# A change to a kernel

A Trainium2 kernel in raw Bass. Each change is traced through the code before it is run; then its result is given, and at the end why.

## The kernel

This version passes the check below. Parts that the changes do not touch are left out, as marked.

~~~python
from contextlib import ExitStack
import numpy as np
import concourse.bass as bass
from concourse import mybir
F32 = mybir.dt.float32
F32R = mybir.dt.float32r
BF16 = mybir.dt.bfloat16
ALU = mybir.AluOpType
ACT = mybir.ActivationFunctionType
AX = mybir.AxisListType
P = 128
NF4 = np.array([-1.0, -0.6961928009986877, -0.5250730514526367, -0.39491748809814453,
                -0.28444138169288635, -0.18477343022823334, -0.09105003625154495, 0.0,
                0.07958029955625534, 0.16093020141124725, 0.24611230194568634,
                0.33791524171829224, 0.44070982933044434, 0.5626170039176941,
                0.7229568362236023, 1.0], dtype=np.float32)
BOUNDS = (NF4[:-1] + NF4[1:]) * np.float32(0.5)
LEVELS = len(BOUNDS)
QBLOCK = 64
EPS = 1e-5
TINY = 1.2e-38
STEEP = float(2.0 ** 64)
def level_bound(i):
    b = BOUNDS[i]
    return float(b if NF4[i + 1] > 0 else np.nextafter(b, np.float32(2.0), dtype=np.float32))
def layer_kernel(nc, x, wq, bq, wk, bk, wv, bv, w1, w2, w3, out):
    B, S, E = x.shape
    T = B * S
    KC = E // P
    H, D = 32, 16
    HID = w1.shape[0]
    NJ = -(-HID // P)
    HLAST = HID - (NJ - 1) * P
    Q4 = 4
    BK, TB = 512, 256
    NBK, NHB = T // BK, T // TB
    TI, GI = TB // Q4, 16
    NG = TI // GI
    GG = NHB * NG
    DV = D + 1
    MV = Q4 * DV
    Q_RUNS = ((0, 3), (0, 2), (0, 1))
    K_RUNS = ((0, 3), (1, 2), (2, 1))
    KS = D * 6
    GROUPS = [range(0, 4), range(4, 8), range(8, NJ)]
    NJG = 4
    STEPS = [(g, b, j) for g in range(len(GROUPS)) for b in range(NBK) for j in GROUPS[g]]
    NS = len(STEPS)
    BLOCK_OF = [g * NBK + b for g, b, _ in STEPS]
    LAST_STEP = [max(s for s in range(NS) if BLOCK_OF[s] == n) for n in range(3 * NBK)]
    FIRST_STEP = [min(s for s in range(NS) if BLOCK_OF[s] == n) for n in range(3 * NBK)]
    def rows_of(j):
        return HLAST if j == NJ - 1 else P
    UNITS = []
    for g, js in enumerate(GROUPS):
        UNITS += [("w", g, j) for j in js] + [("t", g, t) for t in range(2)]
    NU = len(UNITS)
    NU0 = len(GROUPS[0]) + 2
    def valid(g):
        return min(HID, P * (GROUPS[g][-1] + 1)) - P * GROUPS[g][0]
    def even_width(g):
        return -(-valid(g) // QBLOCK) * QBLOCK
    def odd_width(g):
        return -(-(valid(g) + QBLOCK // 2) // QBLOCK) * QBLOCK
    def width(u):
        kind, g, _ = UNITS[u]
        return 2 * E if kind == "w" else even_width(g) + odd_width(g)
    def parts_of(u):
        kind, _, j = UNITS[u]
        return rows_of(j) if kind == "w" else P
    WMAX = max(width(u) for u in range(NU))
    NBMAX = WMAX // QBLOCK
    NY = 3
    xf = x.rearrange("b s e -> (b s) e")
    of = out.rearrange("b s e -> (b s) e")
    w3_pairs = w3.rearrange("(r two) h -> r (two h)", two=2)
    qk_d = nc.dram_tensor("qk_parts", [2, NHB, 3 * E, TB], BF16, kind="Internal").ap()
    v_d = nc.dram_tensor("v_blocks", [NHB, E, TB], F32, kind="Internal").ap()
    x1_d = nc.dram_tensor("x1_parts", [NBK, P, 2, KC, BK], F32, kind="Internal").ap()
    LV_P = [1, 1, 1, 1, 1, 1, 1, 1, 1, 2, 1, 2] * NBK
    LV_P[:4] = [0] * 4
    LV_A = [2] * GG
    LV_F = [(2, 2)] * (8 * NJG) + [(0, 0)] * (NS - 8 * NJG)
    LV_F[:2] = [(0, 2)] * 2
    LV_F[2] = (0, 4)
    LV_F[4:20] = [(2, 3)] * 16
    TURNS = [("w", 0, c) for c in range(KC)] + [("x", 0, c) for c in range(KC)]
    for b in range(NBK):
        if b == 0:
            TURNS += [("w", 1, c) for c in range(KC)] + [("w", 2, c) for c in range(KC)]
        if b + 1 < NBK:
            TURNS += [("x", b + 1, c) for c in range(KC)]
    HEADS = [range(0, 7), range(7, 14), range(14, 21), range(21, 28), range(28, 32)]
    CT_AT = {8 * b + 10: b for b in range(NBK - 1)}
    XT_AT = {8 * b + 13 + k: [("xt", b, 2 * k), ("xt", b, 2 * k + 1)] for b in range(NBK - 1) for k in range(2)}
    for G in range(GG):
        if G in CT_AT:
            TURNS += [("ct", CT_AT[G], k) for k in range(len(HEADS))]
        TURNS += XT_AT.get(G, [])
    TAIL_1 = [("f", 0, s) for s in range(2)]
    TAIL_2 = [("f", u, s) for u in range(1, 3) for s in range(2)]
    TAIL_3 = [("f", u, s) for u in range(3, NU0) for s in range(2)]
    TURNS += TAIL_1 + TAIL_2 + [("ct", NBK - 1, k) for k in range(len(HEADS))] + TAIL_3
    F_TURNS = {0: [("xt", NBK - 1, 0), ("xt", NBK - 1, 1)], 1: [("xt", NBK - 1, 2), ("xt", NBK - 1, 3)]}
    done = 0
    finished = {}
    for at, n in enumerate(LV_P + LV_A + [sum(p) for p in LV_F]):
        done += n
        while len(finished) < NU and done >= LEVELS * (len(finished) + 1):
            finished[len(finished)] = at - len(LV_P) - len(LV_A)
    for u in range(len(finished), NU):
        finished[u] = 8 * NJG
    at = 2
    for u in range(NU0, NU):
        g = UNITS[u][1]
        at = max(at, finished[u] + 1, (g - 2) * NBK * NJG + NBK * NJG + 1 if g == 2 else 0)
        for s in range(2):
            if len(F_TURNS.get(at, [])) >= 2:
                at += 1
            F_TURNS.setdefault(at, []).append(("f", u, s))
    assert done >= LEVELS * NU
    for s in range(NS):
        TURNS += F_TURNS.get(s, [])
    TURN = {key: n for n, key in enumerate(TURNS)}
    HIGH = {key: n for n, key in enumerate(k for k in TURNS if k[0] != "ct")}
    with ExitStack() as both, ExitStack() as proj, ExitStack() as att:
        def sb(name, shape, dt, stack=both):
            return stack.enter_context(nc.sbuf_tensor(name, shape, dt))
        def sem(name):
            return both.enter_context(nc.semaphore(name))
        def bank(name, n):
            return both.enter_context(nc.psum_tensor(name, [P, n, 512], F32))
        ident = sb("ident", [P, P], F32)
        bias = sb("bias", [P, 3, KC], F32)
        bound_b = sb("bound_b", [P, LEVELS], F32)
        half_neg = sb("half_neg", [P, Q4], F32)
        st6 = sb("st6", [P, Q4, 6], F32)
        mv = sb("mv", [P, Q4, 2], F32)
        ve = sb("ve", [P, Q4], F32)
        rstd = sb("rstd", [P, Q4], F32)
        nmr = sb("nmr", [P, Q4], F32)
        crec = sb("crec", [P, 2, 7 * Q4], F32)
        smax = sb("smax", [P, 2, GI], F32)
        nf_max = sb("nf_max", [P, 2, NBMAX], F32)
        nf_den = sb("nf_den", [P, NBMAX], F32)
        nf_rec = sb("nf_rec", [P, NBMAX], F32)
        part = sb("part", [P, T // P, E], F32)
        nf_w = sb("nf_w", [P, 2, WMAX], F32)
        nf_acc = sb("nf_acc", [P, 2, WMAX], F32)
        nf_y = sb("nf_y", [P, NY, WMAX], F32)
        w_hl = [sb(f"w_hl{i}", [P, 2, KC, E], F32R, proj) for i in range(3)]
        x_hl = [sb(f"x_hl{i}", [P, 2, KC, BK], F32R, proj) for i in range(2)]
        qk_p = sb("qk_p", [P, 3, 3, BK], BF16, proj)
        qk_r = sb("qk_r", [P, 3, BK], F32, proj)
        v_t = sb("v_t", [P, 2, BK], F32, proj)
        gap = sb("gap", [P, 256], F32, proj)
        wst = sb("wst", [P, 2, KC, E], F32, proj)
        gap2 = sb("gap2", [P, 256], F32, proj)
        dq0 = sb("dq0", [P, 2 * E * len(GROUPS[0]) + 2 * (even_width(0) + odd_width(0))], F32, proj)
        proj.close()
        st_0 = [sb(n, [KS, H, TB], BF16, att) for n in ("q_st0", "k_st0")]
        st_1 = [sb(n, [KS, H, TB], BF16, att) for n in ("q_st1", "k_st1")]
        stacks = (st_0, st_1)
        ctx = sb("ctx", [MV, H, P], F32, att)
        prob = sb("prob", [P, 2, GI, H], F32, att)
        probT = sb("probT", [P, 2, GI, H], F32, att)
        y_tmp = sb("y_tmp", [P, 2, 7 * Q4 * D], F32, att)
        gap3 = sb("gap3", [P, 128], F32, att)
        x1_st = sb("x1_st", [P, 2, 2, BK], F32R, att)
        v_bd = sb("v_bd", [P, MV, TI], F32, att)
        att.close()
        f1_a = [sb(n, [P, 2, KC, NJG * P], F32R) for n in ("f1_ha", "f1_la")]
        f3_a = [sb(n, [P, NJG, E], F32R) for n in ("f3_ha", "f3_la")]
        x1_hl = [sb(f"x1_hl{i}", [P, 2, KC, BK], F32R) for i in range(2)]
        hid_hl = sb("hid_hl", [P, 2, 2, BK], F32R)
        silu = sb("silu", [P, 2, BK], F32)
        f1_b = [sb(n, [P, 2, KC, NJG * P], F32R) for n in ("f1_hb", "f1_lb")]
        f3_b = [sb(n, [P, NJG, E], F32R) for n in ("f3_hb", "f3_lb")]
        f1, f3 = (f1_a, f1_b), (f3_a, f3_b)
        ps_t = bank("ps_t", 2)
        ps_s = bank("ps_s", 2)
        ps_p = bank("ps_p", 4)
        s_ident = sem("s_ident")
        s_const = sem("s_const")
        s_vzero = sem("s_vzero")
        s_x = [sem(f"s_xin{b}") for b in range(NBK)]
        s_w = [sem(f"s_win{i}") for i in range(3)]
        s_bias = sem("s_bias")
        s_tr = sem("s_tr")
        s_th = sem("s_th")
        s_tl = sem("s_tl")
        s_proj = sem("s_proj")
        s_qh = sem("s_qh")
        s_qr = sem("s_qr")
        s_qm = sem("s_qm")
        s_ql = sem("s_ql")
        s_vev = sem("s_vev")
        s_stq = [sem(f"s_stq{i}") for i in range(3)]
        s_stv = [sem(f"s_stv{i}") for i in range(2)]
        s_ldq = [sem(f"s_ldq{i}") for i in range(2)]
        s_ldk = [sem(f"s_ldk{i}") for i in range(2)]
        s_ldv = sem("s_ldv")
        s_score = sem("s_score")
        s_smax = sem("s_smax")
        s_ssub = sem("s_ssub")
        s_exp = sem("s_exp")
        s_probT = sem("s_probT")
        s_pv = sem("s_pv")
        s_ctx = sem("s_ctx")
        s_crec = sem("s_crec")
        s_y = sem("s_y")
        s_bn = sem("s_bn")
        s_mv = sem("s_mv")
        s_ve = sem("s_ve")
        s_rstd = sem("s_rstd")
        s_nmr = sem("s_nmr")
        s_x1 = sem("s_x1")
        s_stx = [sem(f"s_stx{i}") for i in range(2)]
        s_nld = [sem(f"s_nld{i}") for i in range(2)]
        s_nmax = sem("s_nmax")
        s_nden = sem("s_nden")
        s_nrec = sem("s_nrec")
        s_nnorm = sem("s_nnorm")
        s_ny = sem("s_ny")
        s_nacc = sem("s_nacc")
        s_dq = sem("s_dq")
        s_ldx = [sem(f"s_ldx{i}") for i in range(2)]
        s_gate = sem("s_gate")
        s_up = sem("s_up")
# ... lines 230 to 243 left out
        def wait(eng, s, value):
            if value > 0:
                eng.wait_ge(s, value)
        def of_slot(n, slot, slots):
            return (n - slot + slots - 1) // slots
        def parts_stored(eng, tiles):
            for r in range(3):
                wait(eng, s_stq[r], 32 * of_slot(tiles, r, 3))
        def values_stored(eng, tiles):
            for r in range(2):
                wait(eng, s_stv[r], 16 * of_slot(tiles, r, 2))
        def x1_stored(eng, b):
            for r in range(2):
                eng.wait_ge(s_stx[r], 16 * 2 * (b + 1))
        def slot_of(i, part):
            return part if i == 0 else 2 - part
        def psum_free(eng, tau):
            b, k = divmod(tau, 3 * KC)
            if k < 2 * KC:
                eng.wait_ge(s_qr, 2 * KC * b + k + 1)
            else:
                eng.wait_ge(s_vev, KC * b + k - 2 * KC + 1)
        def down_over(eng, step):
            n = BLOCK_OF[step]
            if step == LAST_STEP[n]:
                eng.wait_ge(s_sum, Q4 * (n + 1))
            else:
                eng.wait_ge(s_down, step + 1 - n)
        def blocks(t):
            return t.rearrange("p (b k) -> p b k", k=QBLOCK)
        def dequantised(u):
            kind, g, k = UNITS[u]
            if u >= NU0:
                return nf_acc[0:parts_of(u), u % 2, 0:width(u)]
            at = 2 * E * k if kind == "w" else 2 * E * len(GROUPS[0]) + width(u) * k
            return dq0[:, at:at + width(u)]
        def turn_bank(key):
            return ps_t[:, TURN[key] % 2]
        def turn_shape(key):
# ... lines 283 to 291 left out
            src = src.rearrange("h (j r p) -> h j r p", j=2, r=2)[0:rows, 0:n]
            dst = [t[0:rows, 2 * s:2 * s + n, TB * k:TB * k + TB].rearrange("h j (p r) -> h j r p", r=2)
                   for t in f3[g % 2]]
            if n == 1:
                src, dst = src[:, 0], [d[:, 0] for d in dst]
            return src, dst
        def cols(b, e=None):
            return slice(Q4 * b, Q4 * b + Q4)
        block = both.enter_context(nc.Block())
        @block.sync
        def _(sp):
            loaded = [0]
            def load_x(b):
                for e in range(2):
                    sp.dma_start(part[TI * e:TI * e + TI, cols(b)],
                                 xf[BK * b + TB * e:BK * b + TB * e + TB, :].rearrange("(q i) f -> i q f", q=Q4)
                                 ).then_inc(s_x[b], 16)
            def load_w(i):
                if i == 2:
                    sp.wait_ge(s_tr, TURN[("w", 0, KC - 1)] + 1)
                w = (wq, wk, wv)[i].rearrange("(h m q) e -> q h m e", m=KC, q=Q4)
                for q in range(Q4):
                    sp.dma_start(wst[32 * q:32 * q + 32, i % 2], w[q]).then_inc(s_w[i], 16)
# ... lines 315 to 317 left out
                    return
                loaded[0] += 1
                kind, g, k = UNITS[u]
                wait(sp, s_ny, LEVELS * (u - 1))
                if kind == "w":
                    for w in range(2):
                        sp.dma_start(nf_w[0:parts_of(u), u % 2, E * w:E * w + E],
                                     (w1, w2)[w][P * k:P * k + parts_of(u), :]).then_inc(s_nld[u % 2], 16)
                else:
                    rows = w3_pairs[P * k:P * k + P]
                    first, n, odd = P * GROUPS[g][0], even_width(g), odd_width(g)
                    sp.dma_start(nf_w[:, u % 2, 0:n], rows[:, first:first + n]).then_inc(s_nld[u % 2], 16)
                    first += HID - QBLOCK // 2
                    sp.dma_start(nf_w[:, u % 2, n:n + odd], rows[:, first:first + odd]).then_inc(s_nld[u % 2], 16)
            def levels(n, state=[0]):
                state[0] += n
                while loaded[0] < NU and state[0] >= LEVELS * (loaded[0] - 1):
                    load_unit()
            def load_stack(i, hb):
                stack, runs, s_ld = stacks[hb % 2][i], (Q_RUNS, K_RUNS)[i], (s_ldq, s_ldk)[i][hb % 2]
                row = 0
                for first, n in runs:
                    sp.dma_start(stack[row:row + D * n].rearrange("r h t -> r (h t)"),
                                 qk_d[i, hb, first * E:(first + n) * E].rearrange("(r h) t -> r (h t)", h=H)
                                 ).then_inc(s_ld, 16)
                    row += D * n
            def load_v(hb):
                for q in range(Q4):
                    sp.dma_start(v_bd[32 * q:32 * q + 32, DV * q:DV * q + D],
                                 v_d[hb].rearrange("(d t) s -> t d s", d=D)[:, :, TI * q:TI * q + TI]
                                 ).then_inc(s_ldv, 16)
            load_x(0)
            load_w(0)
            load_unit()
            load_w(1)
            for i, v in enumerate((bq, bk, bv)):
                for q in range(Q4):
                    sp.dma_start(bias[32 * q:32 * q + 32, i, :], v.rearrange("(h m q) -> q h m", m=KC, q=Q4)[q],
                                 allow_slow_non_contiguous=True).then_inc(s_bias, 16)
            load_unit()
            load_w(2)
            for b in range(1, NBK):
                load_x(b)
            for tau in range(3 * KC * NBK + 1):
                b, k = divmod(tau - 1, 3 * KC)
                if tau and k < 2 * KC:
                    i, m = divmod(k, KC)
                    n = 2 * KC * b + k
                    sp.wait_ge(s_ql, n + 1)
                    for e in range(2):
                        sp.dma_start(qk_d[i, 2 * b + e].rearrange("(a f) t -> f a t", a=3)[P * m:P * m + P],
                                     qk_p[:, n % 3, :, TB * e:TB * e + TB]).then_inc(s_stq[n % 3], 16)
                elif tau:
                    m = k - 2 * KC
                    n = KC * b + m
                    sp.wait_ge(s_vev, n + 1)
                    sp.dma_start(v_d[2 * b:2 * b + 2, P * m:P * m + P].rearrange("e f t -> f e t"),
                                 v_t[:, n % 2].rearrange("p (e t) -> p e t", e=2)).then_inc(s_stv[n % 2], 16)
                if tau < len(LV_P):
                    levels(LV_P[tau])
                if tau == 3 * KC * NBK - 4:
                    sp.wait_ge(s_proj, tau)
                    parts_stored(sp, 2 * KC)
                    load_stack(0, 0)
                    load_stack(1, 0)
            values_stored(sp, KC)
            sp.wait_ge(s_vzero, 1 + Q4)
            load_v(0)
            sp.wait_ge(s_proj, 3 * KC * NBK)
            load_stack(0, 1)
            load_stack(1, 1)
            for G in range(GG):
                hb, g = divmod(G, NG)
                levels(LV_A[G])
                if g == 1 and hb:
                    sp.wait_ge(s_pv, NG * hb)
                    values_stored(sp, KC * (hb // 2 + 1))
                    load_v(hb)
                if g == 3 and hb + 2 < NHB:
                    sp.wait_ge(s_score, NG * hb + NG)
                    parts_stored(sp, 2 * KC * ((hb + 2) // 2 + 1))
                    load_stack(0, hb + 2)
                    load_stack(1, hb + 2)
                for key in XT_AT.get(G, []):
                    _, b, c = key
                    sp.wait_ge(s_tl, TURN[key] + 1)
                    sp.dma_start(x1_d[b, :, :, c], x1_st[:, c % 2].bitcast(F32)).then_inc(s_stx[c % 2], 16)
            def load_x1(n):
                if n == 0:
                    sp.wait_ge(s_score, GG)
                elif n == 1:
                    sp.wait_ge(s_tr, TURN[("ct", NBK - 1, len(HEADS) - 1)] + 1)
                else:
                    sp.wait_ge(s_up, LAST_STEP[n - 2] + 1)
                x1_stored(sp, n % NBK)
                sp.dma_start(x1_hl[n % 2][:].bitcast(F32), x1_d[n % NBK]).then_inc(s_ldx[n % 2], 16)
            def store_out(b, q):
                sp.wait_ge(s_o, Q4 * b + q + 1)
                for e in range(2):
                    t0 = BK * b + TB * e + TI * q
                    sp.dma_start(of[t0:t0 + TI, :], part[TI * e:TI * e + TI, Q4 * b + q]).then_inc(s_out, 16)
            load_x1(0)
            load_x1(1)
            for s in range(NS):
                g, b, j = STEPS[s]
                levels(sum(LV_F[s]))
                for key in F_TURNS.get(s, []):
                    if key[0] == "xt":
                        _, bb, c = key
                        sp.wait_ge(s_tl, TURN[key] + 1)
                        sp.dma_start(x1_d[bb, :, :, c], x1_st[:, c % 2].bitcast(F32)).then_inc(s_stx[c % 2], 16)
                n = BLOCK_OF[s]
                if s == LAST_STEP[n] and n + 2 < 3 * NBK:
                    load_x1(n + 2)
                if g == 2 and b and s == FIRST_STEP[n] + 1:
                    for q in range(Q4):
                        store_out(b - 1, q)
            for q in range(Q4):
                store_out(NBK - 1, q)
            sp.wait_ge(s_out, 16 * 2 * Q4 * NBK)
        @block.gpsimd
        def _(pool):
            pool.memset(ident[:], 0.0).then_inc(s_ident, 1)
            pool.wait_ge(s_ident, 1)
            pool.affine_select(out=ident[:], in_=ident[:], compare_op=ALU.not_equal, fill=1.0, base=0,
                               pattern=[[-1, P]], channel_multiplier=1).then_inc(s_ident, 1)
            for i in range(LEVELS):
                pool.memset(bound_b[:, i:i + 1], -level_bound(i) * STEEP).then_inc(s_const, 1)
            pool.memset(half_neg[:], -0.5).then_inc(s_const, 1)
            pool.wait_ge(s_tr, TURN[("w", 2, KC - 1)] + 1)
            pool.memset(v_bd[:], 0.0).then_inc(s_vzero, 1)
            pool.wait_ge(s_vzero, 1)
            for q in range(Q4):
                pool.memset(v_bd[32 * q:32 * q + 32, DV * q + D], 1.0).then_inc(s_vzero, 1)
            for b in range(NBK):
                pool.wait_ge(s_ve, b + 1)
                pool.wait_ge(s_const, LEVELS + 1)
                pool.tensor_tensor(rstd[:], ve[:], half_neg[:], ALU.pow).then_inc(s_rstd, 1)
            for n in range(Q4 * NBK):
                q = n % Q4
                pool.wait_ge(s_ve2, n + 1)
                wait(pool, s_o, n - Q4 + 1)
                pool.tensor_tensor(rstd[:, q:q + 1], ve[:, q:q + 1], half_neg[:, 0:1], ALU.pow).then_inc(s_rstd2, 1)
        @block.scalar
        def _(act):
            level = [0]
            def steep(n):
                for at in range(level[0], min(level[0] + n, LEVELS * NU)):
                    u, i = divmod(at, LEVELS)
                    p, w = parts_of(u), width(u)
                    if i == 0:
                        act.wait_ge(s_nnorm, u + 1)
                    wait(act, s_nacc, at - NY + 1)
                    act.activation(nf_y[0:p, at % NY, 0:w], nf_w[0:p, u % 2, 0:w], ACT.Identity,
                                   bias=bound_b[0:p, i:i + 1], scale=STEEP).then_inc(s_ny, 1)
                level[0] = min(level[0] + n, LEVELS * NU)
            def high(key):
                act.wait_ge(s_tr, TURN[key] + 1)
                kind, k, c = key
                if kind == "w":
                    dst, src = w_hl[k][:, 0, c], turn_bank(key)
                elif kind == "x":
                    if k >= 2:
                        act.wait_ge(s_proj, 3 * KC * (k - 1))
                    dst, src = x_hl[k % 2][:, 0, c], turn_bank(key)
                elif kind == "xt":
                    wait(act, s_stx[c % 2], 16 * (2 * k + c // 2))
                    dst, src = x1_st[:, c % 2, 0], turn_bank(key)
                else:
                    src, dst = turn_shape(key)
                    dst = dst[0]
                    g = UNITS[k][1]
                    if g == 0:
                        act.wait_ge(s_score, GG)
                    elif g == 1:
                        x1_stored(act, NBK - 1)
                    else:
                        down_over(act, NBK * NJG - 1)
                act.activation(dst, src, ACT.Copy).then_inc(s_th, 1)
            def part_high(n):
                b, k = divmod(n, 2 * KC)
                i, m = divmod(k, KC)
                tau = 3 * KC * b + k
                act.wait_ge(s_proj, tau + 1)
                wait(act, s_stq[n % 3], 32 * (n // 3))
                act.activation(qk_p[:, n % 3, slot_of(i, 0)], ps_p[:, tau % 3], ACT.Identity,
                               bias=bias[:, i, m:m + 1]).then_inc(s_qh, 1)
            def part_middle(n):
                i = n % (2 * KC) // KC
                act.wait_ge(s_qr, n + 1)
                act.activation(qk_p[:, n % 3, slot_of(i, 1)], qk_r[:, n % 3], ACT.Copy).then_inc(s_qm, 1)
            def value(n):
                b, m = divmod(n, KC)
                tau = 3 * KC * b + 2 * KC + m
                act.wait_ge(s_proj, tau + 1)
                wait(act, s_stv[n % 2], 16 * (n // 2))
                act.activation(v_t[:, n % 2], ps_p[:, tau % 3], ACT.Identity, bias=bias[:, 2, m:m + 1]
                               ).then_inc(s_vev, 1)
            def exp(G):
                act.wait_ge(s_ssub, G + 1)
                act.activation(prob[:, G % 2], prob[:, G % 2], ACT.Exp, scale=1.0 / float(np.sqrt(np.float32(D)))
                               ).then_inc(s_exp, 1)
            def context(G):
                hb, g = divmod(G, NG)
                b, e = divmod(hb, 2)
                act.wait_ge(s_pv, G + 1)
                if e == 0 and g == 0 and b:
                    act.wait_ge(s_tr, TURN[("ct", b - 1, len(HEADS) - 1)] + 1)
                at = TI * e + GI * g
                act.activation(ctx[:, :, at:at + GI],
                               ps_p[0:MV, (3, 0)[G % 2]].rearrange("p (i h) -> p h i", h=H), ACT.Copy
                               ).then_inc(s_ctx, 1)
            def norm_1(b):
                act.wait_ge(s_nmr, b + 1)
                for q in range(Q4):
                    t = part[:, Q4 * b + q]
                    act.activation(t, t, ACT.Identity, bias=nmr[:, q:q + 1], scale=rstd[:, q:q + 1]
                                   ).then_inc(s_x1, 1)
            def norm_2(b, q):
                act.wait_ge(s_nmr2, Q4 * b + q + 1)
                t = part[:, Q4 * b + q]
                act.activation(t, t, ACT.Identity, bias=nmr[:, q:q + 1], scale=rstd[:, q:q + 1]).then_inc(s_o, 1)
            act.wait_ge(s_const, LEVELS + 1)
            for c in range(KC):
                high(("w", 0, c))
            for c in range(KC):
                high(("x", 0, c))
            act.wait_ge(s_bias, 16 * 3 * Q4)
            for tau in range(3 * KC * NBK):
                b, k = divmod(tau, 3 * KC)
                i, m = divmod(k, KC)
                if b == 0 and i < 2:
                    high(("w", i + 1, m))
                elif b + 1 < NBK and i == 2:
# ... lines 552 to 557 left out
                else:
                    if m == 0:
                        part_middle(2 * KC * b + 2 * KC - 1)
                    value(KC * b + m)
                steep(LV_P[tau])
            for G in range(GG):
                if G >= 3:
# ... lines 565 to 580 left out
            for s in range(NS):
# ... lines 582 to 590 left out
                if s >= 2:
                    down_over(act, s - 2)
                act.activation(hid_hl[0:rows, s % 2, 0], silu[0:rows, s % 2], ACT.Copy).then_inc(s_hh, 1)
                for key in F_TURNS.get(s, []):
                    high(key)
# ... lines 596 to 602 left out
        def _(pe):
            def three(dst, wh, wl, rh, rl, start, stop):
                pe.matmul(dst, wh, rh, start=start, stop=False)
                pe.matmul(dst, wh, rl, start=False, stop=False)
                return pe.matmul(dst, wl, rh, start=False, stop=stop)
            def turn(key):
# ... lines 609 to 629 left out
                else:
# ... lines 631 to 639 left out
                    else:
                        for a, j in enumerate(GROUPS[g][2 * s:2 * s + 2]):
                            for r, first in enumerate((0, even_width(g) + QBLOCK // 2)):
                                first += P * (2 * s + a)
                                t = pe.transpose(dst[0:rows_of(j), TB * a + P * r:TB * a + P * r + P],
                                                 src[:, first:first + rows_of(j)], ident[:])
                t.then_inc(s_tr, 1)
            def project(tau):
                b, k = divmod(tau, 3 * KC)
                i, m = divmod(k, KC)
                if tau >= 3:
                    psum_free(pe, tau - 3)
                if k == 0:
                    pe.wait_ge(s_th, HIGH[("x", b, KC - 1)] + 1)
# ... lines 654 to 658 left out
                for c in range(KC):
                    t = three(ps_p[:, tau % 3], w[:, 0, c, m * P:(m + 1) * P], w[:, 1, c, m * P:(m + 1) * P],
                              xx[:, 0, c], xx[:, 1, c], c == 0, c == KC - 1)
                t.then_inc(s_proj, 1)
            def scores(G):
                hb, g = divmod(G, NG)
# ... lines 665 to 675 left out
            def values(G):
                hb, g = divmod(G, NG)
                if G == 1:
                    pe.wait_ge(s_vev, KC * NBK)
                if g == 0:
                    pe.wait_ge(s_ldv, 16 * Q4 * (hb + 1))
                pe.wait_ge(s_probT, G + 1)
                wait(pe, s_ctx, G - 1)
                for i in range(GI):
                    t = pe.matmul(ps_p[0:MV, (3, 0)[G % 2], i * H:(i + 1) * H], v_bd[:, :, g * GI + i],
                                  probT[:, G % 2, i], start=True, stop=True)
                t.then_inc(s_pv, 1)
# ... lines 688 to 706 left out
            def down(s):
# ... lines 708 to 718 left out
                for q in range(Q4):
                    if s == FIRST_STEP[n]:
                        wait(pe, s_drain, Q4 * (n - 1) + q + 1)
                    hh, hl = (hid_hl[0:rows, s % 2, a, q * P:(q + 1) * P] for a in range(2))
                    t = three(ps_p[:, q], hh, hl, fh, fl, s == FIRST_STEP[n], s == LAST_STEP[n])
                    if s == LAST_STEP[n]:
                        t.then_inc(s_sum, 1)
# ... lines 726 to 730 left out
            for c in range(KC):
                turn(("x", 0, c))
            for tau in range(3 * KC * NBK):
                b, k = divmod(tau, 3 * KC)
                i, m = divmod(k, KC)
                if b == 0 and i < 2:
                    turn(("w", i + 1, m))
                elif b + 1 < NBK and i == 2:
                    turn(("x", b + 1, m))
                project(tau)
            for G in range(GG):
                scores(G)
# ... lines 743 to 767 left out
        def _(dve):
            level = [0]
            def biggest(u):
                p, w = parts_of(u), width(u)
                dve.wait_ge(s_nld[u % 2], 32 * (u // 2 + 1))
                dve.tensor_reduce(nf_max[0:p, u % 2, 0:w // QBLOCK], blocks(nf_w[0:p, u % 2, 0:w]), AX.X, ALU.max,
                                  apply_absolute_value=True).then_inc(s_nmax, 1)
            def denominator(u):
                p, nb = parts_of(u), width(u) // QBLOCK
                dve.wait_ge(s_nmax, u + 1)
                dve.tensor_scalar(nf_den[0:p, 0:nb], nf_max[0:p, u % 2, 0:nb], TINY, None, ALU.max
                                  ).then_inc(s_nden, 1)
            def reciprocal(u):
                p, nb = parts_of(u), width(u) // QBLOCK
                dve.wait_ge(s_nden, u + 1)
                dve.reciprocal(nf_rec[0:p, 0:nb], nf_den[0:p, 0:nb]).then_inc(s_nrec, 1)
            def normalise(u):
                p, w = parts_of(u), width(u)
                dve.wait_ge(s_nrec, u + 1)
                v = blocks(nf_w[0:p, u % 2, 0:w])
                dve.tensor_tensor(v, v, nf_rec[0:p, 0:w // QBLOCK].unsqueeze(2).to_broadcast(
                    [p, w // QBLOCK, QBLOCK]), ALU.mult).then_inc(s_nnorm, 1)
            def scale(u):
                p, w = parts_of(u), width(u)
                dve.wait_ge(s_nacc, LEVELS * (u + 1))
                dve.tensor_tensor(blocks(dequantised(u)), blocks(nf_acc[0:p, u % 2, 0:w]),
                                  nf_max[0:p, u % 2, 0:w // QBLOCK].unsqueeze(2).to_broadcast(
                                      [p, w // QBLOCK, QBLOCK]), ALU.mult).then_inc(s_dq, 1)
            BEFORE = {9: biggest, 10: denominator, 11: reciprocal, 12: normalise}
            def lift(n):
                for at in range(level[0], min(level[0] + n, LEVELS * NU)):
                    u, i = divmod(at, LEVELS)
                    p, w = parts_of(u), width(u)
                    acc, y = nf_acc[0:p, u % 2, 0:w], nf_y[0:p, at % NY, 0:w]
                    dve.wait_ge(s_ny, at + 1)
                    if i == 0:
                        if u - 2 >= NU0:
                            dve.wait_ge(s_tr, TURN[("f", u - 2, 1)] + 1)
                        dve.tensor_scalar(acc, y, float(NF4[1]), float(NF4[0]), ALU.min, ALU.max
                                          ).then_inc(s_nacc, 1)
                    else:
                        dve.wait_ge(s_nacc, at)
                        dve.scalar_tensor_tensor(out=acc, in0=y, scalar=float(NF4[i + 1]), in1=acc,
                                                 op0=ALU.min, op1=ALU.max).then_inc(s_nacc, 1)
                    if i in BEFORE and u + 1 < NU:
                        BEFORE[i](u + 1)
                    if i == LEVELS - 1:
                        scale(u)
                level[0] = min(level[0] + n, LEVELS * NU)
            def low(key):
                dve.wait_ge(s_th, HIGH[key] + 1)
                kind, k, c = key
                src = turn_bank(key)
                if kind == "w":
                    hi, lo = w_hl[k][:, 0, c], w_hl[k][:, 1, c]
                elif kind == "x":
                    hi, lo = x_hl[k % 2][:, 0, c], x_hl[k % 2][:, 1, c]
                elif kind == "xt":
                    hi, lo = x1_st[:, c % 2, 0], x1_st[:, c % 2, 1]
                else:
                    src, (hi, lo) = turn_shape(key)
                dve.tensor_tensor(lo, src, hi.bitcast(F32), ALU.subtract).then_inc(s_tl, 1)
            def part_rest(n):
                b, k = divmod(n, 2 * KC)
                i, m = divmod(k, KC)
                dve.wait_ge(s_qh, n + 1)
                dve.scalar_tensor_tensor(out=qk_r[:, n % 3], in0=ps_p[:, (3 * KC * b + k) % 3],
                                         scalar=bias[:, i, m:m + 1], in1=qk_p[:, n % 3, slot_of(i, 0)],
                                         op0=ALU.add, op1=ALU.subtract).then_inc(s_qr, 1)
            def part_low(n):
                i = n % (2 * KC) // KC
                dve.wait_ge(s_qm, n + 1)
                dve.tensor_tensor(qk_p[:, n % 3, slot_of(i, 2)], qk_r[:, n % 3], qk_p[:, n % 3, slot_of(i, 1)],
                                  ALU.subtract).then_inc(s_ql, 1)
            def scores_of(G):
                return ps_s[:, G % 2].rearrange("p (i t) -> p i t", t=H)
            def highest(G):
                dve.wait_ge(s_score, G + 1)
                dve.tensor_reduce(smax[:, G % 2], scores_of(G), AX.X, ALU.max).then_inc(s_smax, 1)
            def shift(G):
                dve.wait_ge(s_smax, G + 1)
                dve.tensor_tensor(prob[:, G % 2], scores_of(G), smax[:, G % 2].unsqueeze(2).to_broadcast([P, GI, H]),
                                  ALU.subtract).then_inc(s_ssub, 1)
            def swap(G):
                dve.wait_ge(s_exp, G + 1)
                wait(dve, s_pv, G - 1)
                dve.transpose(probT[:, G % 2].rearrange("p i h -> p (i h)"),
                              prob[:, G % 2].rearrange("p i h -> p (i h)")).then_inc(s_probT, 1)
            def add_context(b):
                for k, hs in enumerate(HEADS):
                    key = ("ct", b, k)
                    n, h = len(HEADS) * b + k, len(hs)
                    dve.wait_ge(s_tr, TURN[key] + 1)
                    src = turn_bank(key)[:, 0:h * MV].rearrange("p (h q d) -> p h q d", q=Q4, d=DV)
                    rec = crec[:, k % 2, 0:h * Q4].rearrange("p (h q) -> p h q", q=Q4)
                    dve.reciprocal(rec, src[:, :, :, D]).then_inc(s_crec, 1)
                    dve.wait_ge(s_crec, n + 1)
                    tmp = y_tmp[:, k % 2, 0:h * Q4 * D].rearrange("p (h q d) -> p h q d", q=Q4, d=D)
                    dve.tensor_tensor(tmp, src[:, :, :, 0:D], rec.unsqueeze(3).to_broadcast([P, h, Q4, D]), ALU.mult
                                      ).then_inc(s_tl, 1)
                    dve.wait_ge(s_tl, TURN[key] + 1)
                    y = part[:, cols(b), D * hs[0]:D * (hs[-1] + 1)].rearrange("p q (h d) -> p h q d", d=D)
                    dve.tensor_tensor(y, y, tmp, ALU.add).then_inc(s_y, 1)
            def moments(b):
                dve.wait_ge(s_y, len(HEADS) * (b + 1))
                for q in range(Q4):
                    dve.bn_stats(st6[:, q], part[:, Q4 * b + q]).then_inc(s_bn, 1)
                for q in range(Q4):
                    dve.wait_ge(s_bn, Q4 * b + q + 1)
                    dve.bn_aggr(mv[:, q], st6[:, q]).then_inc(s_mv, 1)
                dve.wait_ge(s_mv, Q4 * (b + 1))
                dve.tensor_scalar(ve[:], mv[:, :, 1], EPS, None, ALU.add).then_inc(s_ve, 1)
            def mean_shift(b):
                dve.wait_ge(s_rstd, b + 1)
                dve.scalar_tensor_tensor(out=nmr[:], in0=mv[:, :, 0], scalar=-1.0, in1=rstd[:],
                                         op0=ALU.mult, op1=ALU.mult).then_inc(s_nmr, 1)
            for c in range(KC):
                low(("w", 0, c))
            for c in range(KC):
                low(("x", 0, c))
            for step in (biggest, denominator, reciprocal, normalise):
                step(0)
            dve.wait_ge(s_bias, 16 * 3 * Q4)
            for tau in range(3 * KC * NBK):
                b, k = divmod(tau, 3 * KC)
                i, m = divmod(k, KC)
                if b == 0 and i < 2:
                    low(("w", i + 1, m))
                elif b + 1 < NBK and i == 2:
                    low(("x", b + 1, m))
                if i < 2:
                    n = 2 * KC * b + k
                    part_rest(n)
                    if k:
                        part_low(n - 1)
                elif m == 0:
                    part_low(2 * KC * b + 2 * KC - 1)
                lift(LV_P[tau])
            for G in range(GG):
                highest(G)
                if G:
# ... lines 909 to 932 left out
            def drain(n):
                b = n % NBK
                for q in range(Q4):
                    dve.wait_ge(s_sum, Q4 * n + q + 1)
                    t = part[:, Q4 * b + q]
                    dve.tensor_tensor(t, ps_p[:, q], t, ALU.add).then_inc(s_drain, 1)
                    if n >= 2 * NBK:
                        a = Q4 * b + q + 1
# ... lines 941 to 970 left out
_INS = ["L0_attn_hidden_states", "L0_attn_wq", "L0_attn_bq", "L0_attn_wk", "L0_attn_bk", "L0_attn_wv",
        "L0_attn_bv", "L0_ffn_w1", "L0_ffn_w2", "L0_ffn_w3"]
def kernel(**inputs):
# ... lines 974 to 977 left out
    for name in _INS:
        a = np.ascontiguousarray(inputs[name])
        arrays[f"in_{name}"] = a
        args.append(nc.dram_tensor(f"in_{name}", a.shape, mybir.dt.from_np(a.dtype), kind="ExternalInput").ap())
    shape = inputs["L0_attn_hidden_states"].shape
    args.append(nc.dram_tensor("out_0", shape, F32, kind="ExternalOutput").ap())
# ... lines 984 to 987 left out
~~~

## The check

Each version is built for the chip and then run in the instruction-level simulator with its race detector on. The run must end, and the outputs must be finite and agree with the reference within bounds. A version can fail by a data race, a semaphore race, a deadlock, NaN or inf, wrong values, a read of memory that it has not written, or a refusal by the build. The simulator fills memory that was never written with NaN and refuses most reads of bytes that still belong to an earlier tile.

## Change 1, to the kernel above

~~~diff
--- before.py
+++ after.py
@@ -42,6 +42,7 @@
     Q_RUNS = ((0, 3), (0, 2), (0, 1))
     K_RUNS = ((0, 3), (1, 2), (2, 1))
     KS = D * 6
+    TS = TB + 16
     GROUPS = [range(0, 4), range(4, 8), range(8, NJ)]
     NJG = 4
     STEPS = [(g, b, j) for g in range(len(GROUPS)) for b in range(NBK) for j in GROUPS[g]]
@@ -74,7 +75,7 @@
     xf = x.rearrange("b s e -> (b s) e")
     of = out.rearrange("b s e -> (b s) e")
     w3_pairs = w3.rearrange("(r two) h -> r (two h)", two=2)
-    qk_d = nc.dram_tensor("qk_parts", [2, NHB, 3 * E, TB], BF16, kind="Internal").ap()
+    qk_d = nc.dram_tensor("qk_parts", [2, NHB, 3 * E, TS], BF16, kind="Internal").ap()
     v_d = nc.dram_tensor("v_blocks", [NHB, E, TB], F32, kind="Internal").ap()
     x1_d = nc.dram_tensor("x1_parts", [NBK, P, 2, KC, BK], F32, kind="Internal").ap()
     LV_P = [1, 1, 1, 1, 1, 1, 1, 1, 1, 2, 1, 2] * NBK
@@ -150,22 +151,21 @@
         nf_y = sb("nf_y", [P, NY, WMAX], F32)
         w_hl = [sb(f"w_hl{i}", [P, 2, KC, E], F32R, proj) for i in range(3)]
         x_hl = [sb(f"x_hl{i}", [P, 2, KC, BK], F32R, proj) for i in range(2)]
-        qk_p = sb("qk_p", [P, 3, 3, BK], BF16, proj)
+        qk_p = sb("qk_p", [P, 3, 3, BK + TS - TB], BF16, proj)
         qk_r = sb("qk_r", [P, 3, BK], F32, proj)
         v_t = sb("v_t", [P, 2, BK], F32, proj)
         gap = sb("gap", [P, 256], F32, proj)
         wst = sb("wst", [P, 2, KC, E], F32, proj)
-        gap2 = sb("gap2", [P, 256], F32, proj)
+        gap2 = sb("gap2", [P, 640], F32, proj)
         dq0 = sb("dq0", [P, 2 * E * len(GROUPS[0]) + 2 * (even_width(0) + odd_width(0))], F32, proj)
         proj.close()
-        st_0 = [sb(n, [KS, H, TB], BF16, att) for n in ("q_st0", "k_st0")]
-        st_1 = [sb(n, [KS, H, TB], BF16, att) for n in ("q_st1", "k_st1")]
+        st_0 = [sb(n, [KS, H, TS], BF16, att) for n in ("q_st0", "k_st0")]
+        st_1 = [sb(n, [KS, H, TS], BF16, att) for n in ("q_st1", "k_st1")]
         stacks = (st_0, st_1)
         ctx = sb("ctx", [MV, H, P], F32, att)
         prob = sb("prob", [P, 2, GI, H], F32, att)
         probT = sb("probT", [P, 2, GI, H], F32, att)
-        y_tmp = sb("y_tmp", [P, 2, 7 * Q4 * D], F32, att)
-        gap3 = sb("gap3", [P, 128], F32, att)
+        y_tmp = sb("y_tmp", [P, 7 * Q4 * D], F32, att)
         x1_st = sb("x1_st", [P, 2, 2, BK], F32R, att)
         v_bd = sb("v_bd", [P, MV, TI], F32, att)
         att.close()
@@ -183,6 +183,7 @@
         s_ident = sem("s_ident")
         s_const = sem("s_const")
         s_vzero = sem("s_vzero")
+        s_pad = sem("s_pad")
         s_x = [sem(f"s_xin{b}") for b in range(NBK)]
         s_w = [sem(f"s_win{i}") for i in range(3)]
         s_bias = sem("s_bias")
@@ -358,6 +359,7 @@
             load_w(2)
             for b in range(1, NBK):
                 load_x(b)
+            sp.wait_ge(s_pad, 1)
             for tau in range(3 * KC * NBK + 1):
                 b, k = divmod(tau - 1, 3 * KC)
                 if tau and k < 2 * KC:
@@ -366,7 +368,7 @@
                     sp.wait_ge(s_ql, n + 1)
                     for e in range(2):
                         sp.dma_start(qk_d[i, 2 * b + e].rearrange("(a f) t -> f a t", a=3)[P * m:P * m + P],
-                                     qk_p[:, n % 3, :, TB * e:TB * e + TB]).then_inc(s_stq[n % 3], 16)
+                                     qk_p[:, n % 3, :, TB * e:TB * e + TS]).then_inc(s_stq[n % 3], 16)
                 elif tau:
                     m = k - 2 * KC
                     n = KC * b + m
@@ -437,6 +439,7 @@
             sp.wait_ge(s_out, 16 * 2 * Q4 * NBK)
         @block.gpsimd
         def _(pool):
+            pool.memset(qk_p[:, :, :, BK:], 0.0).then_inc(s_pad, 1)
             pool.memset(ident[:], 0.0).then_inc(s_ident, 1)
             pool.wait_ge(s_ident, 1)
             pool.affine_select(out=ident[:], in_=ident[:], compare_op=ALU.not_equal, fill=1.0, base=0,
@@ -500,12 +503,12 @@
                 tau = 3 * KC * b + k
                 act.wait_ge(s_proj, tau + 1)
                 wait(act, s_stq[n % 3], 32 * (n // 3))
-                act.activation(qk_p[:, n % 3, slot_of(i, 0)], ps_p[:, tau % 3], ACT.Identity,
+                act.activation(qk_p[:, n % 3, slot_of(i, 0), 0:BK], ps_p[:, tau % 3], ACT.Identity,
                                bias=bias[:, i, m:m + 1]).then_inc(s_qh, 1)
             def part_middle(n):
                 i = n % (2 * KC) // KC
                 act.wait_ge(s_qr, n + 1)
-                act.activation(qk_p[:, n % 3, slot_of(i, 1)], qk_r[:, n % 3], ACT.Copy).then_inc(s_qm, 1)
+                act.activation(qk_p[:, n % 3, slot_of(i, 1), 0:BK], qk_r[:, n % 3], ACT.Copy).then_inc(s_qm, 1)
             def value(n):
                 b, m = divmod(n, KC)
                 tau = 3 * KC * b + 2 * KC + m
@@ -832,12 +835,12 @@
                 i, m = divmod(k, KC)
                 dve.wait_ge(s_qh, n + 1)
                 dve.scalar_tensor_tensor(out=qk_r[:, n % 3], in0=ps_p[:, (3 * KC * b + k) % 3],
-                                         scalar=bias[:, i, m:m + 1], in1=qk_p[:, n % 3, slot_of(i, 0)],
+                                         scalar=bias[:, i, m:m + 1], in1=qk_p[:, n % 3, slot_of(i, 0), 0:BK],
                                          op0=ALU.add, op1=ALU.subtract).then_inc(s_qr, 1)
             def part_low(n):
                 i = n % (2 * KC) // KC
                 dve.wait_ge(s_qm, n + 1)
-                dve.tensor_tensor(qk_p[:, n % 3, slot_of(i, 2)], qk_r[:, n % 3], qk_p[:, n % 3, slot_of(i, 1)],
+                dve.tensor_tensor(qk_p[:, n % 3, slot_of(i, 2), 0:BK], qk_r[:, n % 3], qk_p[:, n % 3, slot_of(i, 1), 0:BK],
                                   ALU.subtract).then_inc(s_ql, 1)
             def scores_of(G):
                 return ps_s[:, G % 2].rearrange("p (i t) -> p i t", t=H)
@@ -862,7 +865,7 @@
                     rec = crec[:, k % 2, 0:h * Q4].rearrange("p (h q) -> p h q", q=Q4)
                     dve.reciprocal(rec, src[:, :, :, D]).then_inc(s_crec, 1)
                     dve.wait_ge(s_crec, n + 1)
-                    tmp = y_tmp[:, k % 2, 0:h * Q4 * D].rearrange("p (h q d) -> p h q d", q=Q4, d=D)
+                    tmp = y_tmp[:, 0:h * Q4 * D].rearrange("p (h q d) -> p h q d", q=Q4, d=D)
                     dve.tensor_tensor(tmp, src[:, :, :, 0:D], rec.unsqueeze(3).to_broadcast([P, h, Q4, D]), ALU.mult
                                       ).then_inc(s_tl, 1)
                     dve.wait_ge(s_tl, TURN[key] + 1)
~~~

### Trace

**Step 1. The hunks in order.**
- New constant `TS = TB + 16` = 272.
- `qk_d` rows grow from 256 to 272 columns.
- `qk_p` becomes `[P, 3, 3, 528]` and `gap2` 640 floats. The four stacks become `[KS, H, TS]`, `y_tmp` loses its pair dimension, and `gap3` goes.
- New semaphore `s_pad`.
- SP gains `wait_ge(s_pad, 1)` before the tau loop, and its stores read `TB * e:TB * e + TS`.
- Pool gains a memset of `qk_p[:, :, :, BK:]` that increments `s_pad`.
- ACT `part_high` and `part_middle`, and DVE `part_rest` and `part_low`, take `0:BK`.
- `add_context` uses one `y_tmp` for every `k`.

**Step 2. Shapes.** `H, D = 32, 16` and `MV` heads in ranges of D give E = 512, KC = 4. The proj, att and feed-forward tensors start at one base, since `proj.close()` and `att.close()` release their stacks before the next allocation. Sizes below are bytes per partition from that base.

**Step 3. The new pad and its stores.** For e = 0 the store reads columns 0..271 of `qk_p`, all below 512, which ACT and DVE wrote. For e = 1 it reads 256..527; 512..527 come from the Pool memset. Does anything read them first? SP passes `sp.wait_ge(s_pad, 1)` before any store, so that closes. The destination has 272 columns, so the shapes agree. A BF16 memset by Pool in SBUF is no PSUM access. The engines' `0:BK` slices keep 512 elements against `ps_p[:, tau % 3]`, and never touch the pad.

**Step 4. Loading the stacks.** `stack[row:row + D*n]` flattens to 32 × 272 = 8704 elements per partition, and the source `(r h) t -> r (h t)` with h = 32 gives the same 8704. Rows are 48 + 32 + 16 = 96 = KS. Shapes agree.

**Step 5. The single `y_tmp`.** With k = 0 the add reads `tmp`; with k = 1 the product writes it. May the write overtake that read? Between them stands `dve.reciprocal(rec, ...)` with `s_crec`, and `dve.wait_ge(s_crec, n + 1)` before the product. The Trainium skill's ScalarE/VectorE queues are strict FIFO, and the reciprocal, issued behind the add, must complete before the product goes. The add's own read of `tmp` waits on `s_tl`. This closes.

**Step 6. The proj layout after the change.**
- `w_hl0` 0..16384, `w_hl1` ..32768, `w_hl2` 32768..49152 (each 2·4·512·4).
- `x_hl0` ..65536, `x_hl1` ..81920.
- `qk_p` 9·528·2 = 9504, ..91424; `qk_r` ..97568; `v_t` ..101664; `gap` ..102688.
- `wst` ..119072; `gap2` 2560, ..121632; `dq0` from 121632.

**Step 7. The att layout after the change.**
- Each stack is 32·272·2 = 17408: `q_st0` 0..17408, `k_st0` 17408..34816, `q_st1` ..52224, `k_st1` ..69632.
- `ctx` ..86016, `prob` ..90112, `probT` ..94208, `y_tmp` 1792, ..96000.
- `x1_st` ..104192; `v_bd` 68·64·4 = 17408, ..121600.

Before the change each stack was 16384, so `st_0` ended at 32768, exactly the end of `w_hl1`.

**Step 8. Does `v_bd` touch `dq0`?** It ends at 121600 and `dq0` starts at 121632, so no. It begins at 104192, inside `wst`. Its memset waits for the last `("w", 2, KC - 1)` turn, after which `wst` has no reader in the printed lines. Closed.

**Step 9. Does `st_0` still cover only dead bytes?** `k_st0` now ends at 34816, which is 2048 bytes into `w_hl2`. Those 2048 bytes are `w_hl[2][:, 0, 0, :]`: high part, chunk c = 0, all 512 columns, on partitions 0..95. `load_stack(1, 0)` writes them on the last run: the final elements of each row (h near 31) land there.

When is it issued? At `tau == 3 * KC * NBK - 4`, behind `sp.wait_ge(s_proj, tau)`. With NBK = 4, tau = 44. So 44 projections are complete: indices 0..43, ending with the K projections of the last block. Indices 44..47 have `divmod(k, KC)` i = 2, the V projections of block 3. Their matmuls read `w[:, 0, c, m*P:(m+1)*P]` for c = 0 from the V weights; the line choosing `w` is left out, but `w_hl[2]` is the converted V weight and three tensors are indexed by i.

**Step 10. Does another wait order the load behind the V projections?**
- In that same SP iteration, tau - 1 = 43, so n = 31 and `sp.wait_ge(s_ql, 32)`. `part_low(31)` runs on DVE at tau = 44 before any value work. It waits for `s_qm` 32, which ACT gives from `part_middle(31)`, issued before `value(KC * b + m)`, the call that waits for `s_proj` 45.
- `parts_stored(sp, 2 * KC)` asks only for block 0's eight tiles.
- `levels(LV_P[tau])` can wait on `s_ny` for unit loading, but ACT's `steep(LV_P[44])` follows `value(12)`. Could such a wait demand levels made after projection 47? `load_unit` waits for `LEVELS * (u - 1)` completed levels. SP's count follows the totals up to the current tau, and the final level within it needs at most the work at tau = 44. Projections 45..47 stay unordered.
- `sp.wait_ge(s_proj, 3 * KC * NBK)` comes after, before `load_stack(0, 1)`.

No printed line holds the load until projection 47 has finished, so the DMA write and the PE reads conflict. This holds for any NBK.

**Step 11. The other stacks.** `q_st1` covers 34816..52224 and `k_st1` up to 69632, over `w_hl2`, `x_hl0` and `x_hl1`. They follow `s_proj` = 48, so all projections are complete. Closed.

**Step 12. Feed-forward overlays.** `x1_hl0` 49152..65536 lies in `st_1` and waits for `s_score`. `x1_hl1` 65536..81920 lies in `k_st1` and `ctx`, and waits for the last `ct` turn, which is later on PE than the scores. `y_tmp`, `x1_st` and `v_bd` now fall under `f1_b` (94208..126976), whose writes wait for `x1_stored`. `ctx` and `prob` now also reach over `qk_p`; the waits that guard this are partly left out and are not judged.

**Step 13. Space.** HID is not printed. With HID = 1376 and T = 2048, WMAX = 1088. Small tensors padded to 32 bytes take 1600, `part` 32768, and the `nf` trio 8704 + 8704 + 13056 = 30464: 64832. Adding `dq0` (25088) brings the overlay to 146720, for a total of 211552 against about 212,800 (about 208 KiB). It fits by about 1,200 bytes, so a refusal is unlikely.

**Step 14. Weighing.** The pad, the single `y_tmp` and `v_bd` close. The overlay of `k_st0` on the first 2 KiB of `w_hl2` does not: the early load was admitted because `st_0` ended where `w_hl1` ends, and now it does not. The race exists on every schedule for a detector that follows semaphores. Wrong V values would follow only if the DMA lands first. The forecast is a data race between `load_stack(1, 0)` and the last V projections.

Verdict before the run: it fails with a data race (chance of passing: 4 in 100).

### Result

The version failed with a data race.

~~~text
RaceCondition: Single-core race (core 0)
WRITE(k_st0) without proper synchronization with prior op READ(w_hl2) which is PE instruction #642, but this WRITE is only synchronized with PE instructions through #640. The current op is SDMA packets on HWDGE queue of SP (qSPDynamicHW) engines 0,1,2,3,4,5,6,7,8,9,10,11,12,13,14,15 (#121 on engine 0).
Prior Instruction I-2765 :  PE Matmult out=[dt.float32@ps_p_set+1024:[[2048, 128], [1, 512]]] in=[dt.float32r@x_hl1_set+2048:[[4096, 128], [1, 512]], dt.float32r@w_hl2_set:[[4096, 128], [1, 128]]] start_tensor_calc=False stop_tensor_calc=False tile_size=(128, 128) tile_position=(0, 0) 
Current Instruction I-226 :  SP DMACopy out=[dt.bfloat16@k_st0_set:[[8704, 48], [1, 8704]]] in=[dt.bfloat16@qk_parts_set+3342336:[[8704, 48], [1, 8704]]] queue=qSPDynamicHW mode=Copy oob_is_err=True cce_op=AluOpType.bypass single_packet=False ant_dge_precooked=True  update:S[s_ldk0]+=16
~~~

## Trying a fix

Steps 9 and 10 found it. PE #642 is projection 44's second matmul reading `w_hl2`; `load_stack(1, 0)`, I-226, is ordered only through #640. Its write must follow projection 47. Moving that load behind the printed wait for 48 keeps the padded layout.

~~~diff
--- before.py
+++ after.py
@@ -382,9 +382,9 @@
                     parts_stored(sp, 2 * KC)
                     load_stack(0, 0)
-                    load_stack(1, 0)
             values_stored(sp, KC)
             sp.wait_ge(s_vzero, 1 + Q4)
             load_v(0)
             sp.wait_ge(s_proj, 3 * KC * NBK)
+            load_stack(1, 0)
             load_stack(0, 1)
             load_stack(1, 1)
~~~

Every read of `w_hl2` is complete at `s_proj` 48, so the K load is ordered. `load_stack(0, 0)` ends at 17408 and touches only finished weights. Counts on `s_ldk0` and sizes are unchanged, and no projection waits for this load, so no deadlock follows. The remaining risk is a second overlap hidden behind the first: `ctx` over `qk_p`, likely guarded in left-out lines because `prob` lay there before. A pass is likely. Chance of passing: 86 in 100.

The patched version passed the check.

The run confirms the forecast: with the K load behind all projections, no second fault showed in the simulator; the patched version was not run on a chip. The patch cures the race and keeps the padded rows, the larger stacks and the single `y_tmp`. It gives up the overlap of `load_stack(1, 0)` with projections 44 to 47. The forecast's guard for `ctx` over `qk_p` is a guess at left-out lines; the pass agrees with it, but no run tested it alone.

## Why change 1 failed

The rule is that two accesses to the same bytes race when at least one of them writes and nothing orders them, whatever names the tensors carry. The message shows such a pair: the write of `k_st0` and the read of `w_hl2`. Before the change `k_st0` ended at 32768, exactly where `w_hl2` begins, so a wait that proved projections 0 to 43 was enough for the early load. After it `k_st0` ends at 34816, and projections 44 to 47 still read the 2048 bytes of `w_hl2` that it now covers. The Trainium skill's overview says the engines synchronise only through semaphores, so a chip could compute V from overwritten weights (not run).

The trace in hindsight. The forecast was right. Step 9 decided it, with step 10 showing that no other SP wait covers projections 44 to 47. Step 2 is false in "`MV` heads in ranges of D give E = 512": MV is Q4·DV = 68, and E = H·D = 512. Step 12 is false in "`ctx` and `prob` now also reach over `qk_p`" as to `prob`: it already spanned 81920 to 86016, over `qk_p` from 81920; only `ctx` is new. The same step's "now fall under `f1_b`" is new for `y_tmp` alone: `x1_st` and `v_bd` already spanned 94208 to 119808. Step 9 is false in "on the last run": each of the three K runs writes whole rows on its own partitions, so all three reach `w_hl2`, and the message names the first. Step 13 rests on a guessed HID, though the build did find space. Step 8 leans on the left-out `turn`, and step 9 on the left-out choice of `w`; the message confirms the latter. The pass of the patched version supports steps 3, 5 and 8 in the simulator only.

To carry over. When tensors that reuse the bytes of an earlier phase grow or move, recompute where each one starts and ends against the old tensors below it. Then check that each write into it is ordered after the last read and the last write of the old bytes it covers.
